# A change to a kernel

A Trainium2 kernel in raw Bass. Each change is traced through the code before it is run; then its result is given, and at the end why.

## The inputs

From the reference program:

~~~python
kernel_name = 'mk_macaron_d1_jaxref_r8_17dc33'
~~~

The reference program's inputs, by name, type and shape:

~~~text
L0_attn_x: float32 [8, 512, 128]
L0_attn_W_attn: float32 [384, 128]
L0_attn_W_proj: float32 [128, 128]
L0_attn_lora_attn_A: float32 [128, 64]
L0_attn_lora_attn_B: float32 [64, 384]
L0_attn_lora_proj_A: float32 [128, 64]
L0_attn_lora_proj_B: float32 [64, 128]
L0_attn_bn_gamma: float32 [384]
L0_attn_bn_beta: float32 [384]
L0_ffn_gate_w: float32 [32, 128]
L0_ffn_gate_up_w: float32 [32, 128, 128]
L0_ffn_down_w: float32 [32, 128, 64]
~~~

## The kernel

This version passes the check below. Parts that the changes do not touch are left out, as marked.

~~~python
from contextlib import ExitStack
import numpy as np
import concourse.bass as bass
from concourse import mybir
F32 = mybir.dt.float32
F32R = mybir.dt.float32r
ALU = mybir.AluOpType
ACT = mybir.ActivationFunctionType
AX_X = mybir.AxisListType.X
P = 128
TILES = 4
CHUNK = TILES * P
CHUNKS = 8
EXPERTS = 32
EDIM = 64
PAIRS = EXPERTS // 2
TOPK = 8
EPS = 1e-5
MASKED = -1e30
LAG = 3
GROUP = 4
HSPLIT = 4
UNROLL = 2
class Phase:
    def __init__(self, tensor, scalar, vector, gpsimd, sync):
        self.tensor, self.scalar, self.vector, self.gpsimd, self.sync = tensor, scalar, vector, gpsimd, sync
class Parts:
    def __init__(self, ahead, main):
        self.ahead, self.main = ahead, main
def after(eng, sem, value):
    if not isinstance(value, int) or value > 0:
        eng.wait_ge(sem, value)
def hold(eng, sem, value):
    if isinstance(value, int):
        after(eng, sem, value)
    else:
        eng.wait_ge(sem, value)
        eng.nop(nofuse=True)
def rows(x_sb, c):
    return x_sb[:, TILES * c:TILES * c + TILES, :] if isinstance(c, int) else x_sb[:, bass.ds(TILES * c, TILES), :]
def setup_phase(ctx, nc, d, w, x_sb, bank, qkv):
    def sem(name):
        return ctx.enter_context(nc.semaphore(name))
# ... lines 44 to 58 left out
    causal = qkv["v"][:, 3, :]
    sel = qkv["v"][0:EXPERTS, 4:4 + GROUP, :]
    GUS = 8
    DNS = 4
# ... lines 63 to 69 left out
    copied = sem("copied")
    passed = sem("passed")
# ... lines 72 to 74 left out
    number = {name: n + 1 for n, name in enumerate(steps)}
    b = bank[:, 6, :]
    def sync(sp):
        def gu(q):
            sp.dma_start(gu_nat[:, 4 * q:4 * q + 4, :],
                         d["gate_up"][4 * q:4 * q + 4].rearrange("e (i j) h -> (e i) j h", j=4)).then_inc(gu_in[q], 16)
        def dn(q):
            n = EXPERTS // DNS
            sp.dma_start(dn_nat[:, q * n * EDIM:(q + 1) * n * EDIM].rearrange("h (e k) -> h e k", e=n),
                         d["down"][n * q:n * q + n].rearrange("e h k -> h e k")).then_inc(dn_in[q], 16)
# ... lines 85 to 101 left out
    def loads(act):
        act.dma_start(gate_nat, d["gate"]).then_inc(gate_in, 16)
    def small_loads(sp):
        for dst, src in ((attn_nat, d["W_attn"].rearrange("(m p) c -> p m c", p=P)), (proj_nat, d["W_proj"]),
                         (la_a, d["lora_attn_A"]), (lp_a, d["lora_proj_A"]), (la_b, d["lora_attn_B"]),
                         (lp_b, d["lora_proj_B"]), (bn_nat[0:3, :], d["gamma"].rearrange("(m p) -> m p", p=P)),
                         (bn_nat[3:6, :], d["beta"].rearrange("(m p) -> m p", p=P))):
            sp.dma_start(dst, src).then_inc(small_in, 16)
    def halves(q):
        t = b.rearrange("h (j e f i) -> h f e i j", j=4, e=4, f=2)
        s = slice(2 * q, 2 * q + 2)
        for f, (hi, lo) in enumerate((("g_hi", "g_lo"), ("u_hi", "u_lo"))):
            yield t[:, f], *(w[n][:, s, :].rearrange("h a (b i j) -> h (a b) i j", b=2, j=4) for n in (hi, lo))
    def scalar(act, name):
        act.wait_ge(turned, number[name])
        if name[:2] == "gu":
            for t, hi, lo in halves(int(name[2])):
                i = act.activation(hi, t, ACT.Copy)
        elif name[:2] == "dn":
            q = int(name[2])
            i = act.activation(w["d_hi"][:, 4 * q:4 * q + 4, :].rearrange("p a b -> p (a b)"), b, ACT.Copy)
        elif name == "gate":
            i = act.activation(w["r_hi"][:], b[:, 0:EXPERTS], ACT.Copy)
        elif name == "lora":
            act.activation(la_at, b[0:EDIM, 0:P], ACT.Copy)
            i = act.activation(lp_at, b[0:EDIM, P:2 * P], ACT.Copy)
        elif name == "attn":
            act.activation(w["gamma_beta"][:], b[:, 3 * P:3 * P + 6], ACT.Copy)
            i = act.activation(w["qkv_t"][:], b[:, 0:3 * P], ACT.Copy)
        elif name == "delta":
            i = act.activation(delta, b[:, 0:3 * P], ACT.Copy)
        elif name == "projm":
            i = act.activation(projm_t, b[:, 0:P], ACT.Copy)
        elif name == "comb":
            i = act.activation(w["out_t"][:], b[:, 0:P], ACT.Copy)
        i.then_inc(copied, 1)
    def vector(dve, name):
        dve.wait_ge(copied, number[name])
        if name[:2] == "gu":
            for t, hi, lo in halves(int(name[2])):
# ... lines 142 to 152 left out
        else:
            i = dve.memset(w["nothing"][:], 0.0)
        i.then_inc(passed, 1)
    def gpsimd(pool):
        pool.memset(w["ident"][:], 0.0).then_inc(const_step, 1)
# ... lines 158 to 171 left out
        pool.affine_select(out=sel, in_=sel, compare_op=ALU.is_ge, fill=0.0, base=0,
                           pattern=[[2 * EDIM, GROUP], [1, P]], channel_multiplier=-EDIM).then_inc(const_step, 1)
        pool.wait_ge(const_step, 10)
        pool.affine_select(out=sel, in_=sel, compare_op=ALU.is_ge, fill=0.0, base=EDIM - 1,
                           pattern=[[-2 * EDIM, GROUP], [-1, P]], channel_multiplier=EDIM).then_inc(const_step, 1)
    def tensor(pe, name):
        ident = w["ident"]
        if name == "gate":
            pe.wait_ge(const_step, 2)
            pe.wait_ge(gate_in, 16)
        after(pe, passed, number[name] - 1)
        if name[:2] == "gu":
            q = int(name[2])
            pe.wait_ge(gu_in[q], 16)
            for j in range(4):
                i = pe.transpose(b[:, j * P:j * P + P], gu_nat[:, 4 * q + j, :], ident[:])
        elif name[:2] == "dn":
            q = int(name[2])
            pe.wait_ge(dn_in[q], 16)
            for e in range(4):
                n = 4 * q + e
                i = pe.transpose(b[:, e * P:e * P + P], dn_nat[:, n * P:n * P + P], ident[:])
        elif name == "gate":
            i = pe.transpose(b[:, 0:EXPERTS], gate_nat, ident[0:EXPERTS, 0:EXPERTS])
        elif name == "lora":
            pe.wait_ge(small_in, 16 * 8)
            pe.transpose(b[0:EDIM, 0:P], la_a, ident[:])
            i = pe.transpose(b[0:EDIM, P:2 * P], lp_a, ident[:])
        elif name == "attn":
            for m in range(3):
                pe.transpose(b[:, m * P:m * P + P], attn_nat[:, m, :], ident[:])
            i = pe.transpose(b[:, 3 * P:3 * P + 6], bn_nat, ident[0:6, 0:6])
        elif name == "delta":
            for j in range(3):
                i = pe.matmul(b[:, j * P:j * P + P], la_b[:, j * P:j * P + P], la_at, start=True, stop=True)
        elif name == "projm":
            pe.matmul(b[:, 0:P], proj_nat, ident[:], start=True, stop=False)
            i = pe.matmul(b[:, 0:P], lp_b, lp_at, start=False, stop=True)
        elif name == "comb":
            i = pe.matmul(b[:, 0:P], proj_nat, projm_t, start=True, stop=True)
        i.then_inc(turned, 1)
    setup = Phase(tensor, scalar, vector, gpsimd, sync)
    setup.steps, setup.loads, setup.x_in, setup.const_step = steps, loads, x_in, const_step
    setup.sel, setup.sel_made = sel, 11
    return setup
def ffn_buffers(ctx, nc):
    def sb(name, shape, dt=F32):
        return ctx.enter_context(nc.sbuf_tensor(name, shape, dt))
    def ln_set(name):
        return {"stats": sb(f"{name}_stats", [P, TILES, 6]), "mv": sb(f"{name}_mv", [P, TILES, 2]),
                "ve": sb(f"{name}_ve", [P, TILES, 1]), "rstd": sb(f"{name}_rstd", [P, TILES, 1]),
                "shift": sb(f"{name}_shift", [P, TILES, 1]),
                "xn": sb(f"{name}_xn", [P, TILES, P])}
    small = {n: sb(n, [P, TILES, EXPERTS]) for n in
             ("logits", "rest", "z", "chosen", "th", "den", "den_inv", "num", "wt", "wn")}
    return dict(
        ln_f=ln_set("lnf"), ln_q=ln_set("lnq"),
        x_t=sb("x_t", [P, 2, 2, CHUNK], F32R),
        comb_t=sb("comb_t", [EXPERTS, CHUNK]),
        share=sb("share", [P, 2, GROUP, CHUNK]),
        scaled=sb("scaled", [P, 2, CHUNK]), hid=sb("hid", [P, 2, CHUNK]),
        hid_hi=sb("hid_hi", [P, HSPLIT, CHUNK], F32R), hid_lo=sb("hid_lo", [P, HSPLIT, CHUNK], F32R),
        y_sb=sb("y_sb", [P, CHUNK]), top=sb("top", [P, TILES, TOPK]),
        wsum=sb("wsum", [P, TILES, 1]), winv=sb("winv", [P, TILES, 1]), **small)
def ffn_phase(ctx, nc, tag, w, x_sb, bank, buf, qkv=None, setup=None, final=None, out=None):
    def sem(name):
        return ctx.enter_context(nc.semaphore(f"{name}_{tag}"))
    def ln_sems(name):
        return {n: sem(f"{name}_{n}") for n in ("stats_made", "mv_made", "ve_made", "rstd_made",
                                                "shift_made", "xn_made")}
    ln_f = buf["ln_f"] | ln_sems("lnf")
    ln_q = buf["ln_q"] | ln_sems("lnq") if qkv else None
    x_t, comb_t, share, scaled, hid = buf["x_t"], buf["comb_t"], buf["share"], buf["scaled"], buf["hid"]
    hid_hi, hid_lo, y_sb, top, wsum, winv = buf["hid_hi"], buf["hid_lo"], buf["y_sb"], buf["top"], buf["wsum"], buf["winv"]
    logits, rest, z, chosen, th = buf["logits"], buf["rest"], buf["z"], buf["chosen"], buf["th"]
    den, den_inv, num, wt, wn = buf["den"], buf["den_inv"], buf["num"], buf["wt"], buf["wn"]
    if qkv:
        x2_t, v_t = qkv["x2_t"], qkv["v_t"]
    comb_d = nc.dram_tensor(f"comb_{tag}", [2, EXPERTS, CHUNK], F32, kind="Internal").ap()
    gate_ready = sem("gate_ready")
    up_ready = sem("up_ready")
    silu_made = sem("silu_made")
    scaled_made = sem("scaled_made")
    hid_made = sem("hid_made")
# ... lines 256 to 258 left out
    hi_made = sem("hi_made")
    lo_made = sem("lo_made")
# ... lines 261 to 263 left out
    misc_read = sem("misc_read")
# ... lines 265 to 279 left out
    GATE_BANK, UP_BANK, Y_BANK, SPREAD_BANK, MISC_BANK = 0, 2, 4, 5, 7
    SHARE = 32
    y_bank = bank[:, Y_BANK, :]
    misc = bank[:, MISC_BANK, :]
    NEXT, PREV = 1, -1
    STEPS = [("add", 3, PREV), ("turn_x", 4, NEXT), ("route", 5, NEXT), ("turn_w", 11, NEXT)]
    STEPS += [("turn_n", 12, PREV), ("q", 13, PREV), ("k", 13, PREV), ("v", 13, PREV),
              ("turn_v", 14, PREV)] if qkv else []
    PROJ_BANK = {"q": MISC_BANK, "k": 6, "v": 5}
    N_NEXT = sum(s[2] == NEXT for s in STEPS)
    N_PREV = len(STEPS) - N_NEXT
    def there(step, c):
        if not isinstance(c, int):
            return True
        return c >= 1 if step[2] == PREV else c <= CHUNKS - 2
    def before(c):
        if isinstance(c, int) and c < 1:
            return 0 if c < 0 else N_NEXT
        if isinstance(c, int) and c == CHUNKS:
            return before(c - 1) + N_PREV
        return 2 * N_NEXT + (c - 1) * (N_NEXT + N_PREV)
    def count(name, c):
        return before(c) + ([s[0] for s in STEPS if there(s, c)].index(name) + 1)
    def on_chunks(eng, slot):
        for p in range(PAIRS):
            slot(0, 0, p)
        with eng.Fori(0, (CHUNKS - 2) // UNROLL) as k:
            for u in range(1, 1 + UNROLL):
                for p in range(PAIRS):
                    slot(k * UNROLL + u, u % 2, p)
        for p in range(PAIRS):
            slot(CHUNKS - 1, (CHUNKS - 1) % 2, p)
    def steps_at(c, p, late):
        return [s[0] for s in STEPS if s[1] == p - late and there(s, c)]
    SETUP = setup.steps if setup else {}
    y_half = sem("y_half")
    add_half = sem("add_half")
    final_half = sem("final_half")
    HALVES = [(h, slice(h * CHUNK // 2, (h + 1) * CHUNK // 2), range(h * TILES // 2, (h + 1) * TILES // 2))
              for h in range(2)]
    ADD_BANKS, TURN_BANKS, LAST_BANKS = (7, 3), (0, 1), {"q": 2, "k": 6, "v": 5}
    if qkv:
        mv_half = sem("mv_half")
        rstd_half = sem("rstd_half")
        xn_half = sem("xn_half")
        turn_half = sem("turn_half")
        x2_half = sem("x2_half")
        last_ready = sem("last_ready")
        last_read = sem("last_read")
    def setup_at(c, p):
        return [n for n, at in SETUP.items() if at == p >= 0] if is_first(c) else []
    def is_first(c):
        return isinstance(c, int) and c == 0
    def tensor(pe):
        ident = w["ident"]
        def three(dst, hi, lo, x_hi, x_lo, start, stop):
            pe.matmul(dst, hi, x_hi, start=start, stop=False)
            pe.matmul(dst, hi, x_lo, start=False, stop=False)
            return pe.matmul(dst, lo, x_hi, start=False, stop=stop)
        def down(c, p):
            g = PAIRS * c + p
            if p == 0:
                after(pe, y_made, c)
            after(pe, hi_made, g + 1)
            after(pe, lo_made, g + 1)
            b = p % HSPLIT
            three(y_bank, w["d_hi"][:, p, :], w["d_lo"][:, p, :], hid_hi[:, b, :], hid_lo[:, b, :],
                  p == 0, p == PAIRS - 1).then_inc(down_done, 1)
        def step(name, c, par):
            nxt = 1 - par
            after(pe, misc_read, count("turn_n", c) if name in ("k", "v") else count(name, c) - 1)
            if name == "add":
                after(pe, y_made, c)
                for i in range(TILES):
                    last = pe.transpose(misc[:, i * P:i * P + P], y_sb[:, i * P:i * P + P], ident[:])
            elif name in ("turn_x", "turn_n"):
                ln, k = (ln_f, c + 2) if name == "turn_x" else (ln_q, c)
                after(pe, ln["xn_made"], 2 * k)
                for i in range(TILES):
                    last = pe.transpose(misc[:, i * P:i * P + P], ln["xn"][:, i, :], ident[:])
            elif name == "route":
                for i in range(TILES):
                    s = slice(i * P, i * P + P)
                    o = misc[:, i * EXPERTS:(i + 1) * EXPERTS]
                    pe.matmul(o, x_t[:, nxt, 0, s], w["r_hi"][:], start=True, stop=False)
                    pe.matmul(o, x_t[:, nxt, 1, s], w["r_hi"][:], start=False, stop=False)
                    last = pe.matmul(o, x_t[:, nxt, 0, s], w["r_lo"][:], start=False, stop=True)
            elif name in "qkv":
                m = "qkv".index(name)
                last = pe.matmul(bank[:, PROJ_BANK[name], :], w["qkv_t"][:, m * P:m * P + P], x2_t[:],
                                 start=True, stop=True)
            elif name == "turn_w":
                after(pe, wn_made, c + 2)
                for i in range(TILES):
                    last = pe.transpose(misc[0:EXPERTS, i * P:i * P + P], wn[:, i, :], ident[:])
            elif name == "turn_v":
                for i in range(TILES):
                    last = pe.transpose(misc[:, i * P:i * P + P], v_t[:, i * P:i * P + P], ident[:])
            last.then_inc(misc_ready, 1)
        def spread(p):
            if p == 0:
                pe.wait_ge(setup.const_step, setup.sel_made)
                pe.wait_ge(misc_read, count("turn_w", -1))
            after(pe, share_in[0], SHARE // GROUP * p)
            pe.matmul(bank[:, SPREAD_BANK, :], setup.sel[:, p, :], comb_t[:], start=True,
                      stop=True).then_inc(spread_ready, 1)
        def slot(c, par, p):
            g = PAIRS * c + p
            b = p % 2
            if setup and is_first(c) and p < GROUP:
                spread(p)
            x_hi, x_lo = x_t[:, par, 0, :], x_t[:, par, 1, :]
            if p == 0:
                after(pe, misc_read, before(c))
            after(pe, scaled_made, g - 1)
            three(bank[:, UP_BANK + b, :], w["u_hi"][:, p, :], w["u_lo"][:, p, :],
                  x_hi, x_lo, True, True).then_inc(up_ready, 1)
            after(pe, hid_made, g - 1)
            three(bank[:, GATE_BANK + b, :], w["g_hi"][:, p, :], w["g_lo"][:, p, :],
                  x_hi, x_lo, True, True).then_inc(gate_ready, 1)
            if p >= LAG:
                down(c, p - LAG)
            elif not is_first(c):
                down(c - 1, PAIRS - LAG + p)
            for name in setup_at(c, p):
                setup.tensor(pe, name)
            for name in steps_at(c, p, 0):
                step(name, c, par)
        def tail():
            pe.wait_ge(misc_read, before(CHUNKS))
            for h, s, tiles in HALVES:
                pe.wait_ge(y_half, h + 1)
                for i in tiles:
                    last = pe.transpose(bank[:, ADD_BANKS[h], i * P:i * P + P], y_sb[:, i * P:i * P + P], ident[:])
                last.then_inc(add_half, 1)
            if not qkv:
                return
            for h, s, tiles in HALVES:
                pe.wait_ge(xn_half, h + 1)
                for i in tiles:
                    last = pe.transpose(bank[:, TURN_BANKS[h], i * P:i * P + P], ln_q["xn"][:, i, :], ident[:])
                last.then_inc(turn_half, 1)
            for h, s, tiles in HALVES:
                pe.wait_ge(x2_half, h + 1)
                for m, name in enumerate("qkv"):
                    last = pe.matmul(bank[:, LAST_BANKS[name], s], w["qkv_t"][:, m * P:m * P + P], x2_t[:, s],
                                     start=True, stop=True)
                    if h == 1:
                        last.then_inc(last_ready, 1)
            pe.wait_ge(last_read, 3)
            for i in range(TILES):
                last = pe.transpose(misc[:, i * P:i * P + P], v_t[:, i * P:i * P + P], ident[:])
            last.then_inc(last_ready, 1)
        def ahead(*names):
            for name in names:
                if name in SETUP:
                    setup.tensor(pe, name)
                else:
                    step(name, -1, 1)
        def main():
            on_chunks(pe, slot)
            for p in range(PAIRS - LAG, PAIRS):
                down(CHUNKS - 1, p)
            tail()
        return Parts(ahead, main)
    def scalar(act):
        def copy_y(c):
            after(act, down_done, PAIRS * c)
            act.activation(y_sb[:], y_bank, ACT.Copy).then_inc(y_made, 1)
        def read(name, c, par):
            n = count(name, c)
            nxt = 1 - par
            if name == "turn_x":
                after(act, misc_ready, n)
                act.activation(x_t[:, nxt, 0, :], misc, ACT.Copy).then_inc(misc_half, 1)
            elif name == "turn_w":
                after(act, misc_ready, n)
                after(act, comb_stored, 16 * (c + 1))
                act.activation(comb_t[:], misc[0:EXPERTS, :], ACT.Copy).then_inc(misc_read, 1)
            elif name == "turn_n":
                after(act, misc_ready, n)
                act.activation(x2_t[:], misc, ACT.Copy).then_inc(misc_read, 1)
            elif name in ("q", "k"):
                hold(act, proj_stats_made, 3 * (c - 1) + "qkv".index(name) + 1)
                act.activation(rows(qkv[name], c - 1).rearrange("p a b -> p (a b)"), bank[:, PROJ_BANK[name], :],
                               ACT.Copy).then_inc(misc_read, 1)
            elif name == "v":
                after(act, proj_stats_made, 3 * (c - 1) + 3)
                act.activation(v_t[:], bank[:, PROJ_BANK[name], :], ACT.Copy).then_inc(misc_read, 1)
            elif name == "turn_v":
                hold(act, misc_ready, n)
                act.activation(rows(qkv["v"], c - 1).rearrange("p a b -> p (a b)"), misc,
                               ACT.Copy).then_inc(misc_read, 1)
        def split_hi(g, p):
            after(act, hid_made, g + 1)
            after(act, down_done, g + 1 - HSPLIT)
            act.activation(hid_hi[:, p % HSPLIT, :], hid[:, p % 2, :], ACT.Copy).then_inc(hi_made, 1)
        def ln_apply(ln, chunk, k, part):
            hold(act, ln["shift_made"], k + 1)
            x = rows(x_sb, chunk)
            for i in range(part * TILES // 2, (part + 1) * TILES // 2):
                last = act.activation(ln["xn"][:, i, :], x[:, i, :], ACT.Identity, scale=ln["rstd"][:, i, :],
                                      bias=ln["shift"][:, i, :])
            last.then_inc(ln["xn_made"], 1)
        def tail():
            if qkv:
                act.activation(w["nothing_s"][:], w["eps"][:, 0, :], ACT.Exp)
            act.wait_ge(down_done, PAIRS * CHUNKS)
            act.wait_ge(misc_ready, count("add", CHUNKS - 1))
            for h, s, tiles in HALVES:
                act.activation(y_sb[:, s], y_bank[:, s], ACT.Copy).then_inc(y_half, 1)
            if not qkv:
                return
            for h, s, tiles in HALVES:
                act.wait_ge(turn_half, h + 1)
                act.activation(x2_t[:, s], bank[:, TURN_BANKS[h], s], ACT.Copy).then_inc(x2_half, 1)
            for m, name in enumerate("qkv"):
                act.wait_ge(proj_stats_made, 3 * (CHUNKS - 1) + m + 1)
                dst = v_t[:] if name == "v" else rows(qkv[name], CHUNKS - 1).rearrange("p a b -> p (a b)")
                act.activation(dst, bank[:, LAST_BANKS[name], :], ACT.Copy).then_inc(last_read, 1)
            act.wait_ge(last_ready, 4)
            act.activation(rows(qkv["v"], CHUNKS - 1).rearrange("p a b -> p (a b)"), misc,
                           ACT.Copy).then_inc(last_read, 1)
        def tanh_z(k):
            after(act, z_made, k + 1)
            act.activation(th[:], z[:], ACT.Tanh, scale=0.5).then_inc(th_made, 1)
        def exp_z():
            act.wait_ge(z_made, 1)
            act.activation(th[:], z[:], ACT.Exp).then_inc(th_made, 1)
        def slot(c, par, p):
            g = PAIRS * c + p
            for name in setup_at(c, p - 1):
                setup.scalar(act, name)
            for name in steps_at(c, p, 1):
                read(name, c, par)
            follows = not isinstance(c, int) or c < CHUNKS - 1
            if follows and p in (2, 4):
                ln_apply(ln_f, c + 1, c + 1, p // 2 - 1)
            if follows and p == 7:
                tanh_z(c + 1)
            if qkv and not is_first(c) and p in (11, 12):
                ln_apply(ln_q, c - 1, c - 1, p - 11)
            if setup and is_first(c) and p < GROUP:
                act.wait_ge(spread_ready, p + 1)
                act.activation(share[:, 0, p, :], bank[:, SPREAD_BANK, :],
                               ACT.Copy).then_inc(share_in[0], SHARE // GROUP)
            after(act, gate_ready, g + 1)
            gate_bank = bank[:, GATE_BANK + p % 2, :]
            act.activation(gate_bank, gate_bank, ACT.Silu).then_inc(silu_made, 1)
            if p == LAG - 1 and not is_first(c):
                copy_y(c)
            if not (is_first(c) and p == 0):
                split_hi(g - 1, (p - 1) % PAIRS)
        def ahead(*names):
            for name in names:
                if name == "silu":
                    act.wait_ge(setup.const_step, 4)
                    act.activation(w["nothing_s"][:], w["eps"][:, 0, :], ACT.Silu)
                elif name == "tanh":
                    tanh_z(0)
                elif name == "exp":
                    exp_z()
                elif name == "apply":
                    for part in range(2):
                        ln_apply(ln_f, 0, 0, part)
                elif name in SETUP:
                    setup.scalar(act, name)
                else:
                    read(name, -1, 1)
        def main():
            on_chunks(act, slot)
            split_hi(PAIRS * CHUNKS - 1, PAIRS - 1)
            tail()
        return Parts(ahead, main)
    def vector(dve):
        def ln_stats(ln, chunk, k, also=None, part=None):
            if also is not None:
                hold(dve, misc_read, also)
            elif setup and isinstance(chunk, int) and chunk < 2:
                dve.wait_ge(setup.x_in[chunk], 16)
            x = rows(x_sb, chunk)
            tiles = range(TILES) if part is None else range(part * TILES // 2, (part + 1) * TILES // 2)
            for i in tiles:
                last = dve.bn_stats(ln["stats"][:, i, :], x[:, i, :])
# ... lines 564 to 570 left out
        def ln_shift(ln, k):
            after(dve, ln["rstd_made"], k + 1)
            dve.scalar_tensor_tensor(out=ln["shift"][:], in0=ln["mv"][:, :, 0:1], scalar=-1.0, in1=ln["rstd"][:],
                                     op0=ALU.mult, op1=ALU.mult).then_inc(ln["shift_made"], 1)
        def ln_apply(ln, chunk, k):
            hold(dve, ln["rstd_made"], k + 1)
            x = rows(x_sb, chunk)
            for i in range(TILES):
                made = dve.tensor_scalar(ln["xn"][:, i, :], x[:, i, :], ln["mv"][:, i, 0:1], ln["rstd"][:, i, :],
                                         ALU.subtract, ALU.mult)
                if i == 0:
                    made.then_inc(ln["shift_made"], 1)
            made.then_inc(ln["xn_made"], 2)
        def pick(c, part):
# ... lines 585 to 593 left out
            dve.tensor_copy(logits[:].rearrange("p a b -> p (a b)"),
                            misc[:, 0:TILES * EXPERTS]).then_inc(misc_read, 1)
            hold(dve, misc_read, count("route", c))
            for i in range(TILES):
# ... lines 598 to 600 left out
            dve.tensor_tensor(z[:], logits[:], top[:, :, 0:1].to_broadcast([P, TILES, EXPERTS]),
                              ALU.subtract).then_inc(z_made, 1)
        def weigh(c, part, exp=False):
            k = c + 1
# ... lines 605 to 610 left out
            elif part == 0:
# ... lines 612 to 614 left out
                dve.scalar_tensor_tensor(out=num[:], in0=th[:], scalar=1.0, in1=chosen[:],
                                         op0=ALU.add, op1=ALU.mult).then_inc(num_made, 1)
            elif part == 1 and not exp:
                after(dve, den_made, k + 1)
                dve.reciprocal(den_inv[:], den[:]).then_inc(den_inv_made, 1)
            elif part == 2:
# ... lines 621 to 628 left out
                dve.scalar_tensor_tensor(out=wn[:], in0=wt[:], scalar=0.5,
                                         in1=winv[:].to_broadcast([P, TILES, EXPERTS]),
                                         op0=ALU.mult, op1=ALU.mult).then_inc(wn_made, 1)
        def read(name, c, par):
            n = count(name, c)
            nxt = 1 - par
            if name == "add":
                x = rows(x_sb, c - 1)
                after(dve, misc_ready, n)
                dve.tensor_tensor(x, misc.rearrange("p (a b) -> p a b", a=TILES), x,
                                  ALU.add).then_inc(misc_read, 1)
            elif name == "turn_x":
                after(dve, misc_half, c + 2)
                dve.tensor_tensor(x_t[:, nxt, 1, :], misc, x_t[:, nxt, 0, :].bitcast(F32),
                                  ALU.subtract).then_inc(misc_read, 1)
            elif name == "route":
                pick(c, 0)
            elif name in ("q", "k", "v"):
                m = "qkv".index(name)
                hold(dve, misc_ready, n)
                at = c - 1 + CHUNKS * m
                dst = w["proj_stats"][:, at, :] if isinstance(at, int) else w["proj_stats"][:, bass.ds(at, 1), :]
                dve.bn_stats(dst, bank[:, PROJ_BANK[name], :]).then_inc(proj_stats_made, 1)
        def tail():
            x = rows(x_sb, CHUNKS - 1)
            for h, s, tiles in HALVES:
                dve.wait_ge(add_half, h + 1)
                a = slice(tiles[0], tiles[-1] + 1)
                dve.tensor_tensor(x[:, a, :], bank[:, ADD_BANKS[h], s].rearrange("p (a b) -> p a b", b=P),
                                  x[:, a, :], ALU.add).then_inc(final_half, 1)
                if not qkv:
                    continue
                dve.wait_ge(final_half, h + 1)
                for i in tiles:
                    last = dve.bn_stats(ln_q["stats"][:, i, :], x[:, i, :])
                last.then_inc(ln_q["stats_made"], 1)
                dve.wait_ge(ln_q["stats_made"], CHUNKS + h)
                for i in tiles:
                    last = dve.bn_aggr(ln_q["mv"][:, i, :], ln_q["stats"][:, i, :])
                last.then_inc(mv_half, 1)
            if not qkv:
                return
            for h, s, tiles in HALVES:
                dve.wait_ge(rstd_half, h + 1)
                for i in tiles:
                    last = dve.tensor_scalar(ln_q["xn"][:, i, :], x[:, i, :], ln_q["mv"][:, i, 0:1],
                                             ln_q["rstd"][:, i, :], ALU.subtract, ALU.mult)
                last.then_inc(xn_half, 1)
            for m, name in enumerate("qkv"):
                dve.wait_ge(last_ready, m + 1)
                dve.bn_stats(w["proj_stats"][:, CHUNKS - 1 + CHUNKS * m, :],
                             bank[:, LAST_BANKS[name], :]).then_inc(proj_stats_made, 1)
        def slot(c, par, p):
            g = PAIRS * c + p
            b = p % 2
            for name in setup_at(c, p - 1):
                setup.vector(dve, name)
            for name in steps_at(c, p, 1):
                read(name, c, par)
            follows = not isinstance(c, int) or c < CHUNKS - 1
            if follows and p == 0:
                ln_stats(ln_f, c + 1, c + 1)
            if setup and is_first(c) and p == PAIRS - 1:
                dve.wait_ge(setup.x_in[2], 16)
            if follows and p == 2:
                ln_shift(ln_f, c + 1)
            if follows and p == 7:
                pick(c, 1)
            if follows and p in (8, 9, 10):
                weigh(c, p - 8)
            if qkv and not is_first(c):
                if p in (7, 8):
                    ln_stats(ln_q, c - 1, c - 1, count("add", c), p - 7)
                if p == 10:
                    ln_shift(ln_q, c - 1)
            q = p // GROUP
            if setup and is_first(c) and q == 0:
                dve.wait_ge(share_in[0], SHARE // GROUP * (p + 1))
            elif p % GROUP == 0:
                after(dve, share_in[q % 2], SHARE * (2 * c + q // 2 + 1))
            after(dve, up_ready, g + 1)
            after(dve, hid_made, g - 1)
            dve.tensor_tensor(scaled[:, b, :], bank[:, UP_BANK + b, :],
                              share[:, p // GROUP % 2, p % GROUP, :], ALU.mult).then_inc(scaled_made, 1)
            after(dve, scaled_made, g + 1)
            after(dve, silu_made, g + 1)
            after(dve, lo_made, g - 1)
            dve.tensor_tensor(hid[:, b, :], bank[:, GATE_BANK + b, :], scaled[:, b, :],
                              ALU.mult).then_inc(hid_made, 1)
        def ahead(*names):
            for name in names:
                if name == "stats":
                    if final is not None:
                        dve.wait_ge(final, 1)
                    ln_stats(ln_f, 0, 0)
                elif name == "apply":
                    ln_apply(ln_f, 0, 0)
                elif name == "shift":
                    ln_shift(ln_f, 0)
                elif name in ("weigh", "weigh_exp"):
                    for part in range(3):
                        weigh(-1, part, name == "weigh_exp")
                elif name == "route":
                    pick(-1, 0)
                    pick(-1, 1)
                elif name in SETUP:
                    setup.vector(dve, name)
                else:
                    read(name, -1, 1)
        def main():
            on_chunks(dve, slot)
            tail()
        return Parts(ahead, main)
    def gpsimd(pool):
        def rstd(ln, k):
            after(pool, ln["mv_made"], k + 1)
            pool.tensor_tensor(ln["ve"][:], ln["mv"][:, :, 1:2], w["eps"][:], ALU.add).then_inc(ln["ve_made"], 1)
            after(pool, ln["ve_made"], k + 1)
            pool.tensor_tensor(ln["rstd"][:], ln["ve"][:], w["neg_half"][:], ALU.pow).then_inc(ln["rstd_made"], 1)
        def slot(c, par, p):
            g = PAIRS * c + p
            follows = not isinstance(c, int) or c < CHUNKS - 1
            if follows and p == 0:
                rstd(ln_f, c + 1)
            if qkv and not is_first(c) and p == 8:
                rstd(ln_q, c - 1)
            after(pool, hi_made, g + 1)
            pool.tensor_tensor(hid_lo[:, p % HSPLIT, :], hid[:, p % 2, :],
                               hid_hi[:, p % HSPLIT, :].bitcast(F32), ALU.subtract).then_inc(lo_made, 1)
        def ahead():
            rstd(ln_f, 0)
        def main():
            on_chunks(pool, slot)
            if qkv:
                for h, s, tiles in HALVES:
                    a = slice(tiles[0], tiles[-1] + 1)
                    pool.wait_ge(mv_half, h + 1)
                    pool.tensor_tensor(ln_q["ve"][:, a, :], ln_q["mv"][:, a, 1:2], w["eps"][:, a, :],
                                       ALU.add).then_inc(ln_q["ve_made"], 1)
                    pool.wait_ge(ln_q["ve_made"], CHUNKS + h)
                    pool.tensor_tensor(ln_q["rstd"][:, a, :], ln_q["ve"][:, a, :], w["neg_half"][:, a, :],
                                       ALU.pow).then_inc(rstd_half, 1)
        return Parts(ahead, main)
    def sync(sp):
        def send_comb(k, par):
            hold(sp, misc_read, count("turn_w", k - 1))
            sp.dma_start(comb_d[par], comb_t[:]).then_inc(comb_stored, 16)
        def spread(c, par, q):
            if q == 0:
                hold(sp, comb_stored, 16 * (c + 1))
            hold(sp, scaled_made, PAIRS * c + GROUP * (q - 1))
            for half in range(2):
                src = comb_d[par].rearrange("(n two) t -> two n t", two=2)[half, GROUP * q:GROUP * q + GROUP, :]
                sp.dma_start(share[half * EDIM:half * EDIM + EDIM, q % 2, :, :],
                             src.partition_broadcast(EDIM)).then_inc(share_in[q % 2], 16)
        def store(c):
            hold(sp, misc_read, count("add", c))
            dst = out[c - 1] if isinstance(c, int) else out[bass.ds(c - 1, 1)].rearrange("a t h -> (a t) h")
            sp.dma_start(dst.rearrange("(n p) h -> p n h", p=P), rows(x_sb, c - 1)).then_inc(stored, 16)
        def chunk(c, par):
            spread(c, par, 2)
            if out is not None and not is_first(c):
                store(c)
            spread(c, par, 3)
            if not isinstance(c, int) or c < CHUNKS - 1:
                send_comb(c + 1, 1 - par)
                spread(c + 1, 1 - par, 0)
                spread(c + 1, 1 - par, 1)
        def main():
            send_comb(0, 0)
            if not setup:
                spread(0, 0, 0)
            else:
                sp.wait_ge(comb_stored, 16)
            spread(0, 0, 1)
            chunk(0, 0)
            with sp.Fori(0, (CHUNKS - 2) // UNROLL) as k:
                for u in range(1, 1 + UNROLL):
                    chunk(k * UNROLL + u, u % 2)
            chunk(CHUNKS - 1, (CHUNKS - 1) % 2)
            if out is not None:
                for h, s, tiles in HALVES:
                    a = slice(tiles[0], tiles[-1] + 1)
                    sp.wait_ge(final_half, h + 1)
                    sp.dma_start(out[CHUNKS - 1, s].rearrange("(n p) h -> p n h", p=P),
                                 rows(x_sb, CHUNKS - 1)[:, a, :]).then_inc(stored, 16)
                sp.wait_ge(stored, 16 * (CHUNKS + 1))
# ... lines 816 to 820 left out
def attention_phase(ctx, nc, w, x_sb, bank, buf, qkv, before_it):
    def sb(name, shape, dt=F32):
        return ctx.enter_context(nc.sbuf_tensor(name, shape, dt))
    def sem(name):
        return ctx.enter_context(nc.semaphore(name))
# ... lines 826 to 863 left out
    T_BANK, Y_BANK = 4, 6
    y_bank = o_bank = bank[:, Y_BANK, :]
    SCALE = float(P) ** -0.5
    def on_rows(eng, part, ahead):
        for b in (-1, 0):
            part(b)
        with eng.Fori(1, CHUNKS // 2) as b:
            part(b)
        ahead("part 3 done")
        for b in range(CHUNKS // 2, CHUNKS):
            part(b)
            ahead(f"part {b} done")
        part(CHUNKS)
    def midst(b, ahead):
        if isinstance(b, int) and CHUNKS // 2 <= b < CHUNKS:
            ahead(f"in part {b}")
    def runs(b):
        return not isinstance(b, int) or 0 <= b < CHUNKS
    def scored(b):
        return not isinstance(b, int) or b + 1 < CHUNKS
    def has_last(b):
        return not isinstance(b, int) or b >= 1
    def flat(t, b):
        return rows(t, b).rearrange("p a b -> p (a b)")
    def tensor(pe, ahead):
        pe.wait_ge(before_it.all_read, before_it.reads)
        pe.wait_ge(bn_step, 9)
        pe.matmul(o_bank[:, 0:P], v_shift[:], w["out_t"][:], start=True, stop=True).then_inc(shift_ready, 1)
        def turn(b, j):
            if j == 0:
                after(pe, exp_made, TILES * b + TILES)
            after(pe, (even_made, odd_made)[j % 2], 2 * b + j // 2)
            for i in range(j, TILES):
                last = pe.transpose(bank[:, T_BANK + j % 2, i * P:i * P + P], probs[:, i, j * P:j * P + P],
                                    w["ident"][:])
            last.then_inc(t_ready, 1)
        def scores(b, i):
            if i == 0:
                after(pe, q_made, b + 1)
                after(pe, k_made, b + 1)
            after(pe, exp_made, TILES * (b - 1) + i + 1)
            n = i * P + P
            if i:
                pe.matmul(bank[:, i, 0:i * P], q_n[:, i * P:n], k_n[:, 0:i * P], start=True, stop=True)
            pe.matmul(bank[:, i, i * P:n], q_n[:, i * P:n], k_n[:, i * P:n], start=True, stop=False)
            pe.matmul(bank[:, i, i * P:n], w["ident_b"][:], w["causal_b"][:], start=False,
                      stop=True).then_inc(s_ready, 1)
        def part(b):
            if runs(b):
                turn(b, 0)
                turn(b, 1)
            if has_last(b):
                after(pe, y_made, b)
                for i in range(TILES):
                    last = pe.matmul(o_bank[:, i * P:i * P + P], y_sb[:, i * P:i * P + P], out_v[:],
                                     start=True, stop=True)
                last.then_inc(o_ready, 1)
            if scored(b):
                scores(b + 1, 0)
                scores(b + 1, 1)
            if runs(b):
                turn(b, 2)
                turn(b, 3)
            if scored(b):
                scores(b + 1, 2)
                scores(b + 1, 3)
            midst(b, ahead)
            if isinstance(b, int) and b == 0:
                pe.wait_ge(shift_made, 1)
            if runs(b):
                after(pe, v_made, b + 1)
                after(pe, x_done, b)
                for j in range(TILES):
                    after(pe, (even_made, odd_made)[j % 2], 2 * b + j // 2 + 1)
                    last = pe.matmul(y_bank[:, j * P:CHUNK], v_n[:, j, :], probs_t[:, j, j * P:CHUNK],
                                     start=(j == 0), stop=True, skip_group_check=(j > 0))
                last.then_inc(y_ready, 1)
        on_rows(pe, part, ahead)
    def scalar(act, ahead):
        act.wait_ge(bn_step, 9)
        def exps(b, i):
            after(act, low_made, TILES * b + i + 1)
            after(act, t_ready, TILES * (b - 1) + i + 1)
            after(act, inv_made, b)
            n = i * P + P
            act.activation(probs[:, i, 0:n], bank[:, i, 0:n], ACT.Exp, scale=-1.0, bias=low[:, i:i + 1],
                           accum_out=psum_row[:, i:i + 1]).then_inc(exp_made, 1)
        def odd(b, j):
            after(act, t_ready, TILES * b + j + 1)
            after(act, y_ready, b)
            act.activation(probs_t[:, j, j * P:CHUNK], bank[:, T_BANK + 1, j * P:CHUNK],
                           ACT.Copy).then_inc(odd_made, 1)
        def part(b):
            if scored(b):
                hold(act, s_ready, TILES * (b + 1))
                act.activation(q_n[:], flat(qkv["q"], b + 1), ACT.Identity, scale=q_scale[:],
                               bias=q_shift[:]).then_inc(q_made, 1)
            if not runs(b) and scored(b):
                act.wait_ge(shift_ready, 1)
                act.activation(shift_row[:], o_bank[:, 0:P], ACT.Copy).then_inc(shift_made, 1)
            if runs(b):
                odd(b, 1)
            if scored(b):
                exps(b + 1, 0)
                exps(b + 1, 1)
            midst(b, ahead)
            if runs(b):
                odd(b, 3)
            if scored(b):
                exps(b + 1, 2)
                exps(b + 1, 3)
            if runs(b):
                after(act, y_ready, b + 1)
                after(act, o_ready, b)
                act.activation(y_sb[:], y_bank, ACT.Copy).then_inc(y_made, 1)
        on_rows(act, part, ahead)
    def vector(dve, ahead):
# ... lines 981 to 989 left out
        dve.wait_ge(bn_step, 3)
        dve.tensor_tensor(bn_shift[:], w["gamma_beta"][:, 3:6], bn_mean[:], ALU.subtract).then_inc(bn_step, 1)
        dve.wait_ge(bn_step, 4)
        dve.tensor_scalar(q_scale[:], bn_scale[:, 0:1], -SCALE, None, ALU.mult).then_inc(bn_step, 1)
# ... lines 994 to 998 left out
        def even(b, j):
            after(dve, t_ready, TILES * b + j + 1)
            after(dve, y_ready, b)
            dve.tensor_copy(probs_t[:, j, j * P:CHUNK], bank[:, T_BANK, j * P:CHUNK]).then_inc(even_made, 1)
        def lows(b, i):
            after(dve, s_ready, TILES * b + i + 1)
            after(dve, exp_made, TILES * (b - 1) + i + 1)
            dve.tensor_reduce(low[:, i:i + 1], bank[:, i, 0:i * P + P], AX_X, ALU.min).then_inc(low_made, 1)
# ... lines 1007 to 1043 left out
        def copy_v(b):
            hold(pool, y_ready, b)
            pool.tensor_copy(v_n[:], rows(qkv["v"], b)).then_inc(v_made, 1)
# ... lines 1047 to 1059 left out
def build(nc, x, W_attn, W_proj, lora_attn_A, lora_attn_B, lora_proj_A, lora_proj_B, gamma, beta, gate, gate_up,
# ... lines 1061 to 1064 left out
    with ExitStack() as ctx:
        def sb(name, shape, dt=F32):
            return ctx.enter_context(nc.sbuf_tensor(name, shape, dt))
        bank = ctx.enter_context(nc.psum_tensor("bank", [P, 8, CHUNK], F32))
        x_sb = sb("x_sb", [P, CHUNKS * TILES, P])
        w = {n: sb(n, [P, PAIRS, P], F32R) for n in ("g_hi", "g_lo", "u_hi", "u_lo", "d_hi", "d_lo")}
        w |= {n: sb(n, [P, EXPERTS], F32R) for n in ("r_hi", "r_lo")}
        w |= {"qkv_t": sb("qkv_t", [P, 3 * P]), "nothing": sb("nothing", [P, 1]), "nothing_s": sb("nothing_s", [P, 1]), "out_t": sb("out_t", [P, P]), "ident": sb("ident", [P, P]),
# ... lines 1073 to 1079 left out
        buf = ffn_buffers(ctx, nc)
        setup = setup_phase(ctx, nc, d, w, x_sb, bank, qkv)
        ffn_a = ffn_phase(ctx, nc, "a", w, x_sb, bank, buf, qkv=qkv, setup=setup)
        attn = attention_phase(ctx, nc, w, x_sb, bank, buf, qkv, ffn_a)
        ffn_c = ffn_phase(ctx, nc, "c", w, x_sb, bank, buf, final=attn.x_done, out=out)
        block = ctx.enter_context(nc.Block())
        def between(parts, steps):
            return lambda place: parts.ahead(*steps.get(place, ()))
        @block.sync
        def _(sp):
            setup.sync(sp)
            ffn_a.sync(sp).main()
            ffn_c.sync(sp).main()
        @block.gpsimd
        def _(pool):
            setup.gpsimd(pool)
            a, c = ffn_a.gpsimd(pool), ffn_c.gpsimd(pool)
            a.ahead()
            a.main()
            attn.gpsimd(pool, c.ahead)
            c.main()
        @block.scalar
        def _(act):
            a, c = ffn_a.scalar(act), ffn_c.scalar(act)
            setup.loads(act)
            a.ahead("silu", "gate", "turn_x", "gu0", "tanh", "turn_w")
            a.main()
            attn.scalar(act, between(c, {"in part 4": ["apply"], "part 4 done": ["turn_x"],
                                         "part 5 done": ["exp"], "in part 7": ["turn_w"]}))
            c.main()
        @block.vector
        def _(dve):
            dve.wait_ge(setup.const_step, 4)
            a, c = ffn_a.vector(dve), ffn_c.vector(dve)
            a.ahead("stats", "apply", "gate", "turn_x", "gu0", "route", "weigh")
            a.main()
            attn.vector(dve, between(c, {"part 3 done": ["stats"], "in part 4": ["shift"], "part 4 done": ["turn_x"],
                                         "part 5 done": ["route"], "part 6 done": ["weigh_exp"]}))
            c.main()
        @block.tensor
        def _(pe):
            a, c = ffn_a.tensor(pe), ffn_c.tensor(pe)
            a.ahead("gate", "turn_x", "gu0", "route", "turn_w")
            a.main()
            attn.tensor(pe, between(c, {"part 4 done": ["turn_x"], "in part 5": ["route"], "in part 7": ["turn_w"]}))
            c.main()
_INS = ["L0_attn_x", "L0_attn_W_attn", "L0_attn_W_proj", "L0_attn_lora_attn_A", "L0_attn_lora_attn_B",
        "L0_attn_lora_proj_A", "L0_attn_lora_proj_B", "L0_attn_bn_gamma", "L0_attn_bn_beta",
        "L0_ffn_gate_w", "L0_ffn_gate_up_w", "L0_ffn_down_w"]
def kernel(**inputs):
    import concourse.bacc as bacc
    from concourse.bass_utils import run_bass_kernel_spmd
    nc = bacc.Bacc("TRN2", target_bir_lowering=False, num_devices=1)
    arrays, args = {}, []
    for name in _INS:
        a = np.ascontiguousarray(inputs[name])
        arrays[name] = a
        args.append(nc.dram_tensor(name, a.shape, mybir.dt.from_np(a.dtype), kind="ExternalInput").ap())
    shape = arrays["L0_attn_x"].shape
    args.append(nc.dram_tensor("y_out", shape, F32, kind="ExternalOutput").ap())
    build(nc, *args)
# ... lines 1141 to 1143 left out
~~~

## The check

Each version is built for the chip and then run in the instruction-level simulator with its race detector on. The run must end, and the outputs must be finite and agree with the reference within bounds. A version can fail by a data race, a semaphore race, a deadlock, NaN or inf, wrong values, a read of memory that it has not written, or a refusal by the build. The simulator fills memory that was never written with NaN and refuses most reads of bytes that still belong to an earlier tile.

## Change 1, to the kernel above

~~~diff
--- before.py
+++ after.py
@@ -20,6 +20,7 @@
 LAG = 3
 GROUP = 4
 HSPLIT = 4
+WARM = 10
 UNROLL = 2
 class Phase:
     def __init__(self, tensor, scalar, vector, gpsimd, sync):
@@ -330,6 +331,8 @@
         return [n for n, at in SETUP.items() if at == p >= 0] if is_first(c) else []
     def is_first(c):
         return isinstance(c, int) and c == 0
+    def at_start(c, p):
+        return bool(setup) and is_first(c) and p < GROUP
     def tensor(pe):
         ident = w["ident"]
         def three(dst, hi, lo, x_hi, x_lo, start, stop):
@@ -386,17 +389,21 @@
         def slot(c, par, p):
             g = PAIRS * c + p
             b = p % 2
-            if setup and is_first(c) and p < GROUP:
+            if at_start(c, p) and p >= 2:
                 spread(p)
             x_hi, x_lo = x_t[:, par, 0, :], x_t[:, par, 1, :]
             if p == 0:
-                after(pe, misc_read, before(c))
+                after(pe, misc_read, count("turn_x", -1) if at_start(c, p) else before(c))
             after(pe, scaled_made, g - 1)
             three(bank[:, UP_BANK + b, :], w["u_hi"][:, p, :], w["u_lo"][:, p, :],
                   x_hi, x_lo, True, True).then_inc(up_ready, 1)
             after(pe, hid_made, g - 1)
             three(bank[:, GATE_BANK + b, :], w["g_hi"][:, p, :], w["g_lo"][:, p, :],
                   x_hi, x_lo, True, True).then_inc(gate_ready, 1)
+            if at_start(c, p) and p == 1:
+                step("turn_w", -1, 1)
+                spread(0)
+                spread(1)
             if p >= LAG:
                 down(c, p - LAG)
             elif not is_first(c):
@@ -414,6 +421,8 @@
                 last.then_inc(add_half, 1)
             if not qkv:
                 return
+            for _ in range(WARM):
+                pe.matmul(bank[:, LAST_BANKS["q"], :], w["g_hi"][:, 0, :], x_t[:, 0, 0, :], start=True, stop=True)
             for h, s, tiles in HALVES:
                 pe.wait_ge(xn_half, h + 1)
                 for i in tiles:
@@ -519,13 +528,15 @@
                 tanh_z(c + 1)
             if qkv and not is_first(c) and p in (11, 12):
                 ln_apply(ln_q, c - 1, c - 1, p - 11)
-            if setup and is_first(c) and p < GROUP:
+            after(act, gate_ready, g + 1)
+            gate_bank = bank[:, GATE_BANK + p % 2, :]
+            act.activation(gate_bank, gate_bank, ACT.Silu).then_inc(silu_made, 1)
+            if at_start(c, p):
+                if p == 0:
+                    read("turn_w", -1, 1)
                 act.wait_ge(spread_ready, p + 1)
                 act.activation(share[:, 0, p, :], bank[:, SPREAD_BANK, :],
                                ACT.Copy).then_inc(share_in[0], SHARE // GROUP)
-            after(act, gate_ready, g + 1)
-            gate_bank = bank[:, GATE_BANK + p % 2, :]
-            act.activation(gate_bank, gate_bank, ACT.Silu).then_inc(silu_made, 1)
             if p == LAG - 1 and not is_first(c):
                 copy_y(c)
             if not (is_first(c) and p == 0):
@@ -650,6 +661,11 @@
                 dst = w["proj_stats"][:, at, :] if isinstance(at, int) else w["proj_stats"][:, bass.ds(at, 1), :]
                 dve.bn_stats(dst, bank[:, PROJ_BANK[name], :]).then_inc(proj_stats_made, 1)
         def tail():
+            p, g = PAIRS - 1, PAIRS * CHUNKS
+            dve.wait_ge(hi_made, g)
+            dve.wait_ge(lo_made, g - 1)
+            dve.tensor_tensor(hid_lo[:, p % HSPLIT, :], hid[:, p % 2, :], hid_hi[:, p % HSPLIT, :].bitcast(F32),
+                              ALU.subtract).then_inc(lo_made, 1)
             x = rows(x_sb, CHUNKS - 1)
             for h, s, tiles in HALVES:
                 dve.wait_ge(add_half, h + 1)
@@ -702,7 +718,7 @@
                 if p == 10:
                     ln_shift(ln_q, c - 1)
             q = p // GROUP
-            if setup and is_first(c) and q == 0:
+            if at_start(c, p):
                 dve.wait_ge(share_in[0], SHARE // GROUP * (p + 1))
             elif p % GROUP == 0:
                 after(dve, share_in[q % 2], SHARE * (2 * c + q // 2 + 1))
@@ -748,6 +764,8 @@
         def slot(c, par, p):
             g = PAIRS * c + p
             follows = not isinstance(c, int) or c < CHUNKS - 1
+            if not follows and p == PAIRS - 1:
+                return
             if follows and p == 0:
                 rstd(ln_f, c + 1)
             if qkv and not is_first(c) and p == 8:
@@ -1102,7 +1120,7 @@
         def _(act):
             a, c = ffn_a.scalar(act), ffn_c.scalar(act)
             setup.loads(act)
-            a.ahead("silu", "gate", "turn_x", "gu0", "tanh", "turn_w")
+            a.ahead("silu", "gate", "turn_x", "gu0", "tanh")
             a.main()
             attn.scalar(act, between(c, {"in part 4": ["apply"], "part 4 done": ["turn_x"],
                                          "part 5 done": ["exp"], "in part 7": ["turn_w"]}))
@@ -1119,7 +1137,7 @@
         @block.tensor
         def _(pe):
             a, c = ffn_a.tensor(pe), ffn_c.tensor(pe)
-            a.ahead("gate", "turn_x", "gu0", "route", "turn_w")
+            a.ahead("gate", "turn_x", "gu0", "route")
             a.main()
             attn.tensor(pe, between(c, {"part 4 done": ["turn_x"], "in part 5": ["route"], "in part 7": ["turn_w"]}))
             c.main()
~~~

### Trace

1. The hunks, in order.
 - `WARM = 10` is a new constant.
 - `at_start(c, p)` is a new helper: setup present, c = 0, p < 4.
 - PE `slot`: `spread(0)` and `spread(1)` and the `turn_w` step move after the matmuls of pair 1. The first wait of chunk 0 changes from `before(c)` to `count("turn_x", -1)`.
 - PE `tail`: ten matmuls into bank 2.
 - ACT `slot`: Silu goes before the share copy; `read("turn_w", -1, 1)` comes after Silu of pair 0.
 - DVE `tail`: a subtract into `hid_lo`, which increments `lo_made`.
 - DVE `slot`: the condition is rewritten through `at_start`.
 - Pool `slot`: returns early at c = 7, p = 15.
 - ACT and PE `ahead` lists of phase a lose `"turn_w"`.

2. The constants first. At c = -1, `there` drops the PREV steps and keeps `turn_x`, `route`, `turn_w`. `before(-1)` is 0, so the counts are 1, 2 and 3. `before(0)` is N_NEXT = 3. The old wait at pair 0 of phase a was therefore `misc_read >= 3`; the new one is `misc_read >= 1`. Phase c has no setup, so it keeps 3.

3. What did the wait for 3 bring with it? The third `misc_read` comes from ACT's `turn_w` copy, after `misc_ready` 3, after PE's `turn_w`, after `wn_made` 1 from DVE `weigh`. DVE's order is `"stats", "apply", "gate", "turn_x", "gu0", "route", "weigh"`, so `weigh` stood behind DVE's share of `gu0`, which itself waited for ACT's share through `copied`. The old wait thus covered the weights as well as x_t. The new one must be checked for each operand.

4. Operand x_t, parity 0. `read("turn_x", -1, 1)` has `nxt = 0`. ACT writes the high half with `.then_inc(misc_half, 1)`; DVE waits `misc_half` for c + 2 = 1, writes the low half and increments `misc_read` to 1. Both halves are covered by the wait for 1. This operand closes.

5. Operands `w["u_hi"][:, 0, :]`, `w["u_lo"][:, 0, :]`, `w["g_hi"]` and `w["g_lo"]`, pairs 0 and 1. Who writes them? `halves(0)` takes `slice(0, 2)`. ACT runs `i = act.activation(hi, t, ACT.Copy)` for g and then u, after `act.wait_ge(turned, number["gu0"])`, and increments `copied`. DVE waits for that in `dve.wait_ge(copied, number[name])`. The body that makes the low halves is partly left out, but `passed` is incremented behind it. PE must therefore see `passed` at `number["gu0"]`, or something behind it.

6. PE up to pair 0 in the new order: `a.ahead("gate", "turn_x", "gu0", "route")`, then `main`.
 - `gate` transposes into bank 6.
 - `turn_x` waits for `xn_made` 2.
 - `gu0` runs `after(pe, passed, number[name] - 1)`, which covers only the step before it, then the DMA wait, four transposes and a `turned` increment.
 - `route` runs `after(pe, misc_read, 1)`, then 12 matmuls into bank 7.
 - `slot(0, 0, 0)` waits `misc_read >= 1`, which `route` has already met. `after(pe, scaled_made, -1)` emits nothing.
 - Then comes `three(bank[:, UP_BANK + b, :], w["u_hi"][:, p, :], ...)`.
 No wait in this list names `passed` at the count of `gu0`, nor `copied`.

7. Could `misc_read` 1 still imply `gu0`? DVE increments it in `turn_x`, which precedes `gu0` in DVE's list. ACT likewise handles `turn_x` before `gu0`. It cannot. Could the setup step in slot 0 do it? `for name in setup_at(c, p): setup.tensor(pe, name)` stands after both `three` calls, so its `passed` wait comes too late for pair 0. PE's queue order orders nothing against ACT or DVE; the Trainium skill's overview page says that engines run in parallel and synchronize only through semaphores.

8. The timing makes it tangible. PE's `gu0` transposes must finish before ACT may start two 512-column copies, and DVE follows those. PE meanwhile needs only the 12 narrow `route` matmuls, 32 columns each. If `misc_read` is already 1, PE reads `u_hi` pair 0 while ACT is still copying `g_hi`; `u_hi` is the second copy. Even on a kinder schedule nothing orders PE's reads with those writes. The same holds for `g_hi` and `g_lo`, up to whatever the setup step waits on. This is a race on the SBUF weights, and stale or unwritten contents can be read in consequence.

9. Remaining places. Could moving `turn_w` deadlock? PE reaches `step("turn_w", -1, 1)` after pair 1, waiting for `misc_read` 2 and `wn_made` 1, both from DVE's ahead list. ACT in slot 0 needs `gate_ready` 1, already given, then `misc_ready` 3 from that step. `spread(0)` waits for `misc_read` 3 from ACT's copy; `spread(1)` waits for `share_in[0]` 8. With at most one setup step at p = 0, its `passed` wait is met from the ahead list. The placement of the steps is left out, so more is not claimed.

10. `hid_lo` in the DVE tail: g = 128, p = 15, slot 3. DVE waits `hi_made` 128 and `lo_made` 127. ACT's `split_hi(127, 15)` waited `down_done` 124, which covers the last reader of slot 3 (pair 123). Pool skips exactly this pair, so `lo_made` ends at 128, and the two engines' increments are ordered by the wait for 127. DVE may read two SBUF inputs; all start at partition 0. This closes.

11. Warm matmuls: bank 2 was last used for up and read by DVE into `scaled`. PE has passed `pe.wait_ge(y_half, 2)`, which lies behind `down_done` 128, hence behind every `hid` and `scaled`. The `q` matmuls overwrite bank 2 on the same engine with `start=True` before ACT reads it. The operands are F32R and written long before. This closes.

12. Weighing: the lowered wait at pair 0 keeps x_t ordered and loses the ordering of the `gu0` weights. It is met in the first main slot of phase a, on every schedule as a missing order. NaN or an unwritten read could accompany it, but the forecast is an unordered access to `u_hi`/`u_lo`/`g_hi`/`g_lo`, reported as a data race.

Verdict before the run: it fails with a data race (chance of passing: 5 in 100).

### Result

The version failed with a data race.

~~~text
RaceCondition: Single-core race (core 0)
READ(u_hi) without proper synchronization with prior op WRITE(u_hi) which is Activation instruction #6, but this READ is only synchronized with Activation instructions through #4.
Prior Instruction I-891 : ACT Activation out=[dt.float32r@u_hi_set:[[2048, 128], [1, 256]]] in=[dt.float32@bank_set+3088:[[4096, 128], [32, 4], [1, 16], [128, 4]], 0, 1, 0] func=ActivationFunctionType.Copy  update:S[copied]++1
Current Instruction I-4575 :  PE Matmult wait:S[misc_read_a]>=1 out=[dt.float32@bank_set+1024:[[4096, 128], [1, 512]]] in=[dt.float32r@x_t_set:[[2048, 128], [1, 512]], dt.float32r@u_hi_set:[[2048, 128], [1, 128]]] start_tensor_calc=True stop_tensor_calc=False tile_size=(128, 128) tile_position=(0, 0) 
~~~

## Trying a fix

Steps 5 to 7 already found this fault: the PE Matmult I-4575 waits only for `misc_read_a` 1, while I-891, ACT instruction #6, writes `u_hi` and increments `copied`; PE is ordered with ACT only through #4. A repair must supply `passed` at the count of `gu0`, which also covers both low halves, or something behind it.

~~~diff
--- before.py
+++ after.py
@@ -215,4 +215,5 @@
     setup.steps, setup.loads, setup.x_in, setup.const_step = steps, loads, x_in, const_step
     setup.sel, setup.sel_made = sel, 11
+    setup.passed, setup.number = passed, number
     return setup
 def ffn_buffers(ctx, nc):
@@ -395,4 +396,6 @@
             if p == 0:
                 after(pe, misc_read, count("turn_x", -1) if at_start(c, p) else before(c))
+                if at_start(c, p):
+                    pe.wait_ge(setup.passed, setup.number["gu0"])
             after(pe, scaled_made, g - 1)
             three(bank[:, UP_BANK + b, :], w["u_hi"][:, p, :], w["u_lo"][:, p, :],
~~~

`passed` at `gu0` follows DVE's low halves, and DVE waited for ACT's high halves through `copied`, so all four weight arrays are ordered for pairs 0 and 1. DVE and ACT handle `gu0` before `main`, so this wait closes no cycle; the next `passed` increment needs a later PE transpose. The remaining risk is the left-out placement of setup steps around the moved `turn_w`, or a fault that this race hid. Passing is likely. Chance of passing: 85 in 100.

The patched version passed the check.

The run confirms that the added wait closes the reported race and that no deadlock or second fault lay behind it; the patched version was not run on a chip. The patch cures the fault. It gives up only the overlap of the pair 0 matmuls with the making of the `gu0` weights, which was the race itself, and keeps the moved `turn_w`. That `passed` covers both low halves, and what raises it next, rest partly on left-out lines.

## Why change 1 failed

The deciding rule comes from the code's waits: a count orders only what stands before its increment on the engine that makes it, and what the waits in front of that increment already covered. In the passing kernel `before(0)` = 3 protected these reads, because the third `misc_read` follows `wn_made` and so DVE's `gu0`.

The Trainium skill's overview page says engines synchronize only through semaphores and that unsynced access to the same memory is a real hazard, so a chip could read stale weights. Whether a given run would hit it was not tested.

The trace in hindsight. The cause was right. Steps 6 and 7 decided it, and they hold. Step 8 is false in "two 512-column copies": `halves` splits the 512 columns with f=2, so each copy has 256, as the message's `[1, 256]` shows. The missing order does not depend on that width. Step 5 leaned on DVE's `gu` body and step 9 on "at most one setup step at p = 0", both left out. The patched version keeps the moved `turn_w`, the `hid_lo` subtract and the warm matmuls; its pass shows no deadlock from the placement that step 9 left open and bears out steps 10 and 11, in the simulator only.

To carry over. When a semaphore threshold is lowered to start work earlier, list every read and write that the old count ordered indirectly, here the reads of the `gu0` weights through `weigh` on DVE's queue, and for each find what still orders it or add a wait that does.
